# A change to a kernel

A Trainium2 kernel in raw Bass for eight cores. Each change is traced through the code before it is run; then its result is given, and at the end why.

## The inputs

From the reference program:

~~~python
kernel_name = 'mk_recurrent_d1_jaxref_2048_9c1908'
def setup_inputs(seed: int = 0):
    np.random.seed(seed)
    _w = jnp.asarray
    def _L0_attn_setup():
        import jax, jax.numpy as jnp
        import numpy as np
        B, T, FEATS, HEAD = (2, 2048, 2048, 16)
        DIM_HEAD = FEATS // HEAD
        EPS = float(jnp.finfo(jnp.float32).eps)
        def _rms_norm(u, g):
            return u * jax.lax.rsqrt(jnp.mean(u * u, axis=-1, keepdims=True) + EPS) * g
        key = jax.random.key(seed)
        kx, kw = jax.random.split(key)
        x = jax.random.normal(kx, (B, T, FEATS), dtype=jnp.float32)
        W = jax.random.normal(kw, (FEATS, FEATS), dtype=jnp.float32) / np.sqrt(FEATS)
        g1 = jnp.ones((DIM_HEAD,), dtype=jnp.float32)
        g2 = jnp.ones((DIM_HEAD,), dtype=jnp.float32)
        g3 = jnp.ones((DIM_HEAD,), dtype=jnp.float32)
        return {'x': x, 'W': W, 'g1': g1, 'g2': g2, 'g3': g3}
    _L0_attn_in = _L0_attn_setup()
    def _L0_ffn_setup():
        import jax, jax.numpy as jnp
        import numpy as np
        HIDDEN = 2048
        INTER = 8192
        B, S = (4, 1024)
        def _qmatmul(x, w_int8, scale):
            y = jnp.einsum('bsh,ho->bso', x, w_int8.astype(x.dtype))
            return y * scale
        key = jax.random.key(seed)
        ks = jax.random.split(key, 7)
        x = jax.random.normal(ks[0], (B, S, HIDDEN), dtype=jnp.float32)
        w_gate = jax.random.randint(ks[1], (HIDDEN, INTER), -128, 128, dtype=jnp.int32).astype(jnp.int8)
        w_up = jax.random.randint(ks[2], (HIDDEN, INTER), -128, 128, dtype=jnp.int32).astype(jnp.int8)
        w_down = jax.random.randint(ks[3], (INTER, HIDDEN), -128, 128, dtype=jnp.int32).astype(jnp.int8)
        s_gate = jax.random.uniform(ks[4], (INTER,), dtype=jnp.float32) * 0.02 + 0.001
        s_up = jax.random.uniform(ks[5], (INTER,), dtype=jnp.float32) * 0.02 + 0.001
        s_down = jax.random.uniform(ks[6], (HIDDEN,), dtype=jnp.float32) * 0.02 + 0.001
        return {'x': x, 'w_gate': w_gate, 'w_up': w_up, 'w_down': w_down, 's_gate': s_gate, 's_up': s_up, 's_down': s_down}
    _L0_ffn_in = _L0_ffn_setup()
    _d = {
        "L0_attn_x": _L0_attn_in["x"],
        "L0_attn_W": _L0_attn_in["W"],
        "L0_attn_g1": _L0_attn_in["g1"],
        "L0_attn_g2": _L0_attn_in["g2"],
        "L0_attn_g3": _L0_attn_in["g3"],
        "L0_ffn_w_gate": _L0_ffn_in["w_gate"],
        "L0_ffn_w_up": _L0_ffn_in["w_up"],
        "L0_ffn_w_down": _L0_ffn_in["w_down"],
        "L0_ffn_s_gate": _L0_ffn_in["s_gate"],
        "L0_ffn_s_up": _L0_ffn_in["s_up"],
        "L0_ffn_s_down": _L0_ffn_in["s_down"],
    }
    _x0 = _d["L0_attn_x"]
    _d["L0_attn_x"] = jax.random.normal(jax.random.fold_in(jax.random.key(seed), 1), (4, 2048, 2048), dtype=_x0.dtype)
    del _x0
    return _d
~~~

## The kernel

This version passes the check below. Parts that the changes do not touch are left out, as marked.

~~~python
import numpy as np
import ml_dtypes
import concourse.bass as bass
import concourse.mybir as mybir
from concourse.bass_utils import run_bass_kernel_spmd
from contextlib import ExitStack
F32 = mybir.dt.float32
BF16 = mybir.dt.bfloat16
I8 = mybir.dt.int8
AF = mybir.ActivationFunctionType
AX = mybir.AxisListType
ALU = mybir.AluOpType
KB = 1024
NTB = 16
NH = 16
NT = 2048
NC = 2048
ITOT = 8192
SEMAPHORES = (
    "small_in", "consts_set", "gq_set",
# ... lines 21 to 32 stand in the diff
def build():
    nc = bass.Bass("TRN2", target_bir_lowering=False)
    x_in = nc.dram_tensor("x_in", [NT, NC], F32, kind="ExternalInput")
    wt_in = nc.dram_tensor("wt_in", [NC, NC], F32, kind="ExternalInput")
    ws_in = nc.dram_tensor("ws_in", [NC, NC], F32, kind="ExternalInput")
    g1_in = nc.dram_tensor("g1_in", [128, 1], F32, kind="ExternalInput")
    g2_in = nc.dram_tensor("g2_in", [128, 1], F32, kind="ExternalInput")
    g3_in = nc.dram_tensor("g3_in", [128, 1], F32, kind="ExternalInput")
    wgu_in = nc.dram_tensor("wgu_in", [64, 128, 2, 16, 128], I8, kind="ExternalInput")
    wd_in = nc.dram_tensor("wd_in", [64, 128, 4, 512], I8, kind="ExternalInput")
    sg_in = nc.dram_tensor("sg_in", [128, 64], F32, kind="ExternalInput")
    su_in = nc.dram_tensor("su_in", [128, 64], F32, kind="ExternalInput")
# ... lines 45 to 61 stand in the diff
    sd_bc = sb("sd_bc", [128, 2048], F32, 0)
    xr_t = [sb(f"xr_t{i}", [128, 512], F32, 8 * KB + i * 2 * KB) for i in range(4)]
    s_sb = [sb(f"s_sb{i}", [128, 512], BF16, 16 * KB + i * KB) for i in range(4)]
    dsc = [sb(f"dsc{i}", [128, 512], F32, 20 * KB + i * 2 * KB) for i in range(2)]
    dsl = [sb(f"dsl{i}", [128, 512], F32, 24 * KB + i * 2 * KB) for i in range(2)]
    outs_t = [sb(f"outs_t{i}", [128, 512], F32, 28 * KB + i * 2 * KB) for i in range(2)]
    x_t = [sb(f"x_t{i}", [128, 2048], F32, o)
# ... lines 69 to 121 stand in the diff
            eng.nop().then_inc(stage[own], 1)
# ... lines 123 to 134 stand in the diff
                    if 4 * tb + grp >= 2:
                        t.wait_ge(sem["xnT_set"], xnT_count(tb, grp) - 2)
                    bank = 4 + grp % 2
                    for kk in range(4):
                        k = grp * 4 + kk
                        mm = t.matmul(
                            PS[:, bank * 512 + kk * 128: bank * 512 + (kk + 1) * 128],
                            xn_t[tb % 2][:, 128 * k:128 * (k + 1)], ident[:, :],
                            start=True, stop=True)
                    mm.then_inc(sem["xn_turned"], 1)
            def project(tb):
                t.wait_ge(sem["xnT_set"], 4 * tb + 4)
                for fh in range(2):
                    if tb >= 1:
                        t.wait_ge(sem["rn_set"], 2 * (tb - 1) + fh + 1)
                    pofs = fh * 1024
                    for k in range(16):
                        if tb == 0 and fh == 0 and k % 2 == 0:
                            t.wait_ge(wt_ld[(k // 2) % 2], 16 * (k // 4 + 1))
                        lhsT = (xnT_lo[:, k, 128 * tb:128 * (tb + 1)] if tb < 8
                                else xnT_t[tb % 2][:, k, :])
                        for n in range(2):
                            mm = t.matmul(
                                PS[:, pofs + 512 * n: pofs + 512 * (n + 1)], lhsT,
                                whT[:, k, 1024 * fh + 512 * n: 1024 * fh + 512 * (n + 1)],
                                start=(k == 0), stop=(k == 15))
                    mm.then_inc(sem["w_done"], 1)
            for tb in range(NTB + 1):
                if tb >= 1:
                    project(tb - 1)
                if tb < NTB:
# ... lines 166 to 247 stand in the diff
                pofs = (tb % 2) * 2048
# ... lines 249 to 262 stand in the diff
            join(t, "pe", 3)
            for u in range(128):
                blk, half = divmod(u, 2)
                pg = (u % 4) * 1024
                w = wgu[blk % 4]
                if half == 0:
                    t.wait_ge(wgu_ld[blk % 4], 16 * (blk // 4 + 1))
                if u >= 4:
                    t.wait_ge(sem["fuse_set"], u - 3)
                for k in range(16):
                    t.matmul(PS[:, pg:pg + 512], w[:, 0, k, :],
                             xnT_lo[:, k, 512 * half:512 * (half + 1)],
                             start=(k == 0), stop=(k == 15))
                for k in range(16):
                    mm = t.matmul(PS[:, pg + 512:pg + 1024], w[:, 1, k, :],
                                  xnT_lo[:, k, 512 * half:512 * (half + 1)],
                                  start=(k == 0), stop=(k == 15))
                mm.then_inc(sem["gu_done"], 1)
            for grp in range(64):
                oc, q = divmod(grp, 16)
                t.wait_ge(wd_ld[grp % 8], 16 * (grp // 8 + 1))
                if grp == 15:
                    t.wait_ge(sem["fuse_set"], 128)
                for rt in range(8):
                    if q == 0 and oc == 0:
                        t.wait_ge(sem["fuse_set"], 125 + rt // 2)
                    elif q == 0:
                        t.wait_ge(sem["dn_scaled"], 8 * (oc - 1) + rt + 1)
                    for u in range(4):
                        mm = t.matmul(PS[:, 512 * rt:512 * (rt + 1)],
                                      fuse[:, 4 * q + u, 128 * rt:128 * (rt + 1)],
                                      wdb[grp % 8][:, u, :],
                                      start=(q == 0 and u == 0), stop=(q == 15 and u == 3))
                    if q == 15:
                        mm.then_inc(sem["dn_done"], 1)
                    elif rt == 7:
# ... lines 299 to 308 stand in the diff
                v.wait_ge(sem["ln_stat"], 3 * tb + 1)
                v.tensor_mul(lnst[:, 3:4], lnst[:, 2:3], lnst[:, 2:3]).then_inc(sem["ln_stat"], 1)
                v.wait_ge(sem["ln_stat"], 3 * tb + 2)
                v.tensor_scalar(lnst[:, 4:5], lnst[:, 0:1], 1.0 / 2048.0,
                                lnst[:, 3:4], ALU.mult, ALU.subtract).then_inc(sem["ln_stat"], 1)
                v.wait_ge(sem["ln_rstd"], 2 * tb + 2)
                v.tensor_scalar(lnst[:, 6:7], lnst[:, 2:3], lnst[:, 5:6],
                                -1.0, ALU.mult, ALU.mult).then_inc(sem["ln_nmr"], 1)
            def norm(tb):
                for fh in range(2):
                    i = 2 * tb + fh
                    v.wait_ge(sem["w_sq"], i + 1)
                    v.reduce_sum(
                        rmsS[:, 8 * fh:8 * (fh + 1)],
                        bass.AP(PS, 3072, [[4096, 128], [128, 8], [1, 128]]),
# ... lines 324 to 330 stand in the diff
            for tb in range(NTB + 1):
                if tb < NTB:
                    stats(tb)
                if tb >= 1:
# ... lines 335 to 387 stand in the diff
                v.wait_ge(sem["s_done"], tb + 1)
                if tb >= 2:
                    v.wait_ge(s_st[tb % 2], 16 * (tb // 2))
                v.tensor_copy(s_stage[tb % 2][:, :],
                              PS[:, (tb % 2) * 2048:(tb % 2) * 2048 + 2048]).then_inc(sem["s_staged"], 1)
            v.wait_ge(sem["s_staged"], 8)
            join(v, "dve", 3)
            for u in range(128):
                blk, half = divmod(u, 2)
                pu = (u % 4) * 1024 + 512
                v.wait_ge(sem["gu_done"], u + 1)
                v.wait_ge(sem["silu_set"], u + 1)
                v.scalar_tensor_tensor(
                    fuse[:, blk, 512 * half:512 * (half + 1)], PS[:, pu:pu + 512],
                    suv[:, blk:blk + 1], silu_t[u % 2][:, :],
                    ALU.mult, ALU.mult).then_inc(sem["fuse_set"], 1)
            v.wait_ge(sem["sd_in"], 16)
            def scale_bank(i):
                oc, rt = divmod(i, 8)
# ... lines 407 to 409 left out
                v.tensor_tensor(dsc[i % 2][:, :], PS[:, 512 * rt:512 * (rt + 1)],
                                sd_bc[:, 512 * oc:512 * (oc + 1)],
                                ALU.mult).then_inc(sem["dn_scaled"], 1)
            def gate_and_add(i):
                v.wait_ge(sem["dn_silu"], i + 1)
                v.wait_ge(sb_ld[i % 4], 16 * (i // 4 + 1))
                v.tensor_tensor(dsc[i % 2][:, :], dsl[i % 2][:, :], s_sb[i % 4][:, :],
                                ALU.mult).then_inc(sem["dn_gated"], 1)
                v.wait_ge(xr_ld[i % 4], 16 * (i // 4 + 1))
                if i >= 2:
                    v.wait_ge(o_st[i % 2], 16 * (i // 2))
                v.wait_ge(sem["dn_gated"], i + 1)
                v.tensor_tensor(outs_t[i % 2][:, :], dsc[i % 2][:, :], xr_t[i % 4][:, :],
                                ALU.add).then_inc(sem["dn_out"], 1)
            for oc in range(4):
                scale_bank(8 * oc)
                for rt in range(8):
                    if rt < 7:
                        scale_bank(8 * oc + rt + 1)
# ... lines 429 to 435 stand in the diff
                    s.wait_ge(sem["ln_sums"], tb)
                    s.wait_ge(sem["ln_nmr"], tb)
                s.activation(xsq[:, :], x_t[tb % 3][:, :], AF.Square, bias=0.0, scale=1.0,
                             accum_out=lnst[:, 0:1]).then_inc(sem["ln_sq"], 1)
                s.wait_ge(sem["ln_sq"], tb + 1)
                s.activation(xsq[:, :], x_t[tb % 3][:, :], AF.Identity, bias=0.0, scale=1.0,
                             accum_out=lnst[:, 1:2]).then_inc(sem["ln_sums"], 1)
                s.wait_ge(sem["ln_stat"], 3 * tb + 3)
                s.activation(lnst[:, 5:6], lnst[:, 4:5], AF.Ln,
                             bias=consts[:, C_EPSLN:C_EPSLN + 1], scale=1.0).then_inc(sem["ln_rstd"], 1)
                s.wait_ge(sem["ln_rstd"], 2 * tb + 1)
                s.activation(lnst[:, 5:6], lnst[:, 5:6], AF.Exp, bias=0.0,
                             scale=consts[:, C_NHALF:C_NHALF + 1]).then_inc(sem["ln_rstd"], 1)
# ... lines 449 to 452 left out
                s.activation(xn_t[tb % 2][:, :], x_t[tb % 3][:, :], AF.Identity,
                             bias=lnst[:, 6:7], scale=lnst[:, 5:6]).then_inc(sem["xn_set"], 1)
            def squares(tb):
                for fh in range(2):
                    i = 2 * tb + fh
# ... lines 458 to 460 left out
                    s.activation(
                        bass.AP(PS, 3072, [[4096, 128], [1, 1024]]),
                        bass.AP(PS, fh * 1024, [[4096, 128], [1, 1024]]),
                        AF.Square, bias=0.0, scale=1.0).then_inc(sem["w_sq"], 1)
# ... lines 465 to 467 left out
                    s.activation(rsv[:, 8 * fh:8 * (fh + 1)], rmsS[:, 8 * fh:8 * (fh + 1)], AF.Ln,
                                 bias=consts[:, C_EPSRMS:C_EPSRMS + 1],
                                 scale=consts[:, C_I128:C_I128 + 1]).then_inc(sem["w_rs"], 1)
                    s.wait_ge(sem["w_rs"], 2 * i + 1)
                    s.activation(rsv[:, 8 * fh:8 * (fh + 1)], rsv[:, 8 * fh:8 * (fh + 1)], AF.Exp,
                                 bias=0.0, scale=consts[:, C_NHALF:C_NHALF + 1]).then_inc(sem["w_rs"], 1)
            def copy_xnT(tb):
                if tb >= 10:
                    s.wait_ge(sem["w_done"], 2 * (tb - 1))
                for grp in range(4):
                    bank = 4 + grp % 2
                    s.wait_ge(sem["xn_turned"], 4 * tb + grp + 1)
                    dst = (xnT_lo[:, 4 * grp:4 * (grp + 1), 128 * tb:128 * (tb + 1)] if tb < 8
                           else xnT_t[tb % 2][:, 4 * grp:4 * (grp + 1), :])
                    s.copy(dst, PS[:, bank * 512:(bank + 1) * 512]).then_inc(sem["xnT_set"], 1)
            for tb in range(NTB + 1):
                if tb < NTB:
                    layernorm(tb)
                if tb >= 1:
                    squares(tb - 1)
                if tb < NTB:
                    copy_xnT(tb)
# ... lines 490 to 531 stand in the diff
                blk = u // 2
                pg = (u % 4) * 1024
                s.wait_ge(sem["gu_done"], u + 1)
                if u >= 2:
                    s.wait_ge(sem["fuse_set"], u - 1)
                s.activation(silu_t[u % 2][:, :], PS[:, pg:pg + 512], AF.Silu,
                             bias=0.0, scale=sgv[:, blk:blk + 1]).then_inc(sem["silu_set"], 1)
            for i in range(32):
                s.wait_ge(sem["dn_scaled"], i + 1)
                if i >= 2:
                    s.wait_ge(sem["dn_gated"], i - 1)
                s.activation(dsl[i % 2][:, :], dsc[i % 2][:, :], AF.Silu,
                             bias=0.0, scale=1.0).then_inc(sem["dn_silu"], 1)
        @block.sync
        def sp_queue(y):
            y.dma_start(out=gv[:, 0:1], in_=g1_in.ap()).then_inc(sem["small_in"], 16)
            y.dma_start(out=gv[:, 1:2], in_=g2_in.ap()).then_inc(sem["small_in"], 16)
# ... lines 549 to 554 stand in the diff
                    y.wait_ge(sem["xn_set"], tb - 2)
                y.dma_start(out=x_t[tb % 3][:, :],
                            in_=x_in[128 * tb:128 * (tb + 1), :]).then_inc(x_ld[tb % 3], 16)
# ... lines 558 to 563 stand in the diff
                y.dma_start(out=s_dram[128 * tb:128 * (tb + 1), :],
                            in_=s_stage[tb % 2][:, :]).then_inc(s_st[tb % 2], 16)
            y.wait_ge(s_st[0], 64)
            y.wait_ge(s_st[1], 64)
            join(y, "sp", 3)
            y.wait_ge(sem["gu_done"], 128)
            y.dma_start(out=sd_bc[:, :],
                        in_=bass.AP(sd_in, 0, [[0, 128], [1, 2048]])).then_inc(sem["sd_in"], 16)
            def load_x_and_s(i):
                oc, rt = divmod(i, 8)
                y.dma_start(out=xr_t[i % 4][:, :],
# ... lines 575 to 581 left out
            for i in range(32):
                oc, rt = divmod(i, 8)
                y.wait_ge(sem["dn_out"], i + 1)
                y.dma_start(out=out_hbm[128 * rt:128 * (rt + 1), 512 * oc:512 * (oc + 1)],
                            in_=outs_t[i % 2][:, :]).then_inc(o_st[i % 2], 16)
                if i + 4 < 32:
                    load_x_and_s(i + 4)
            y.wait_ge(o_st[0], 256)
            y.wait_ge(o_st[1], 256)
        @block.gpsimd
        def pool(g):
            g.memset(consts[:, C_EPSLN:C_EPSLN + 1], 1e-5).then_inc(sem["consts_set"], 1)
# ... lines 594 to 603 stand in the diff
                g.dma_start(out=whT[:, 2 * kk:2 * kk + 2, :],
                            in_=wt_in[256 * kk:256 * (kk + 1), :].rearrange(
                                "(k p) c -> p k c", k=2)).then_inc(wt_ld[kk % 2], 16)
# ... lines 607 to 623 stand in the diff
                    g.wait_ge(sem["gu_done"], 2 * (blk - 3))
                    g.wait_ge(wgu_ld[blk % 4], 16 * (blk // 4))
                g.dma_start(out=wgu[blk % 4][:, :, :, :],
                            in_=wgu_in[blk, :, :, :, :]).then_inc(wgu_ld[blk % 4], 16)
            for grp in range(64):
                if grp < 8:
                    g.wait_ge(sem["gu_done"], 2 * (61 + grp // 2))
                else:
                    seen = grp - 7
                    g.wait_ge(sem["dn_group"], seen - seen // 16)
                    if seen % 16 == 0:
                        g.wait_ge(sem["dn_done"], seen // 2)
                    g.wait_ge(wd_ld[grp % 8], 16 * (grp // 8))
                g.dma_start(out=wdb[grp % 8][:, :, :],
                            in_=wd_in[grp, :, :, :]).then_inc(wd_ld[grp % 8], 16)
# ... lines 639 to 644 left out
def kernel(L0_attn_x, L0_attn_W, L0_attn_g1, L0_attn_g2, L0_attn_g3,
# ... lines 646 to 665 left out
    ident = np.eye(128).astype(ml_dtypes.bfloat16)
    common = {
        "wt_in": wt, "ws_in": W, "g1_in": g1, "g2_in": g2, "g3_in": g3,
        "wgu_in": wgu, "wd_in": wd4, "sg_in": sgv, "su_in": suv,
        "sd_in": sd, "id_in": ident,
    }
    in_maps = []
    for c in range(8):
# ... lines 674 to 676 left out
        else:
            xc = np.ascontiguousarray(np.concatenate([x[b][1024:], x[b][:1024]], axis=0))
# ... lines 679 to 686 left out
~~~

## The check

Each version is built for the chip and then run in the instruction-level simulator with its race detector on. The run must end, and the outputs must be finite and agree with the reference within bounds. A version can fail by a data race, a semaphore race, a deadlock, NaN or inf, wrong values, a read of memory that it has not written, or a refusal by the build. The simulator fills memory that was never written with NaN and refuses most reads of bytes that still belong to an earlier tile.

## Change 1, to the kernel above

~~~diff
--- before.py
+++ after.py
@@ -21,12 +21,11 @@
     "x_in0", "x_in1", "x_in2", "wt_lo", "wt_hi",
     "ln_sq", "ln_sums", "ln_stat", "ln_rstd", "ln_nmr", "xn_set", "xn_turned", "xnT_set",
     "w_done", "w_sq", "w_red", "w_rs", "rn_set",
-    "rn_turned", "rnT_set", "rnTq_set", "att_done", "exp_done",
-    "emb_set", "emf_set", "eng_set", "lns_set", "nm_diff", "nmu_set",
-    "cs_done", "vv2_set", "y1_done", "cs_copied", "cs_scaled", "s_own", "s_all", "rs_set",
-    "fcol_set", "fbf_set", "vv1_set", "f_turned", "frow_set", "fbc_done", "fbc_set",
-    "scy1_set", "y2_done", "scy2_set", "y_set",
-    "ws_lo_in", "ws_hi_in", "s_done", "s_staged", "s_out0", "s_out1",
+    "shift_max", "shift_set",
+    "rnT_in0", "rnT_in1", "rnTq_set", "att_done", "exp_done",
+    "cs_done", "cs_copied", "s_all", "rs_set", "f_out", "f_in", "vv1_set",
+    "y1_done", "y1s_set", "y2_done", "y_set",
+    "s_done", "s_staged", "s_out0", "s_out1",
     "sd_in", "gu_done", "silu_set", "fuse_set",
     "dn_group", "dn_done", "dn_scaled", "dn_silu", "dn_gated", "dn_out",
 )
@@ -45,17 +44,16 @@
     sd_in = nc.dram_tensor("sd_in", [1, NC], F32, kind="ExternalInput")
     id_in = nc.dram_tensor("id_in", [128, 128], BF16, kind="ExternalInput")
     out_hbm = nc.dram_tensor("out", [1024, NC], F32, kind="ExternalOutput")
+    f_dram = nc.dram_tensor("f_dram", [NH, 1024], F32, kind="Internal")
     s_dram = nc.dram_tensor("s_dram", [1024, NC], BF16, kind="Internal")
     base = (nc.sbuf_base + 31) & ~31
     def sb(name, shape, dtype, off):
         return nc.alloc_sbuf_tensor_at(name, shape, dtype, offset=base + off)
     xnT_lo = sb("xnT_lo", [128, 16, 1024], BF16, 0)
-    whT = sb("whT", [128, 16, 2048], BF16, 32 * KB)
-    Ei = sb("Ei", [128, 16, 1024], BF16, 32 * KB)
-    ws_hi = sb("ws_hi", [128, 8, 2048], BF16, 32 * KB)
-    y_st = sb("y_st", [128, 16, 1024], BF16, 64 * KB)
+    rn = sb("rn", [128, 16, 2048], BF16, 32 * KB)
+    whT = sb("whT", [128, 16, 2048], BF16, 96 * KB)
+    E = sb("E", [128, 24, 1024], BF16, 96 * KB)
     fuse = sb("fuse", [128, 64, 1024], BF16, 32 * KB)
-    rn = sb("rn", [128, 16, 2048], BF16, 96 * KB)
     wgu = [sb(f"wgu{i}", [128, 2, 16, 128], BF16, 160 * KB + i * 8 * KB) for i in range(4)]
     wdb = [sb(f"wdb{i}", [128, 4, 512], BF16, 160 * KB + i * 4 * KB) for i in range(8)]
     silu_t = [sb(f"silu_t{i}", [128, 512], F32, 192 * KB + 2 * KB * i) for i in range(2)]
@@ -69,53 +67,47 @@
            for i, o in enumerate((160 * KB, 168 * KB, 192 * KB))]
     xn_t = [sb(f"xn_t{i}", [128, 2048], BF16, 176 * KB + i * 4 * KB) for i in range(2)]
     xnT_t = [sb(f"xnT_t{i}", [128, 16, 128], BF16, 184 * KB + i * 4 * KB) for i in range(2)]
-    rnT = sb("rnT", [128, 2048], BF16, 160 * KB)
-    rnTq = sb("rnTq", [128, 2048], BF16, 164 * KB)
-    vv1 = sb("vv1", [128, 16, 128], BF16, 168 * KB)
-    vv2 = sb("vv2", [128, 16, 128], BF16, 172 * KB)
-    escr = sb("escr", [128, 1024], BF16, 176 * KB)
-    frow = sb("frow", [1, 1024], BF16, 178 * KB)
-    scY1 = sb("scY1", [128, 1024], F32, 180 * KB)
-    scY2 = sb("scY2", [128, 1024], F32, 184 * KB)
-    f_bc = sb("f_bc", [128, 1024], F32, 188 * KB)
-    ws_lo = sb("ws_lo", [128, 8, 2048], BF16, 160 * KB)
+    rnT = [sb(f"rnT{i}", [128, 16, 128], BF16, 144 * KB + i * 4 * KB) for i in range(2)]
+    rnTq = [sb(f"rnTq{i}", [128, 16, 128], BF16, 152 * KB + i * 4 * KB) for i in range(2)]
+    vv1 = sb("vv1", [128, 16, 128], BF16, 160 * KB)
+    escr = sb("escr", [128, 1024], BF16, 164 * KB)
+    f_bc = sb("f_bc", [128, 1024], F32, 168 * KB)
+    y1s = sb("y1s", [128, 1024], F32, 172 * KB)
+    ws = [sb(f"ws{i}", [128, 2048], BF16, o * KB) for i, o in enumerate(
+        (176, 180, 184, 188, 192, 196, 128, 132, 136, 140, 144, 148, 152, 156, 164, 203))]
     xsq = sb("xsq", [128, 2048], BF16, 203 * KB)
-    s_stage = [sb(f"s_stage{i}", [128, 2048], BF16, 192 * KB + i * 4 * KB) for i in range(2)]
+    s_stage = [sb(f"s_stage{i}", [128, 2048], BF16, 96 * KB + i * 4 * KB) for i in range(2)]
     sml = 200 * KB
     consts = sb("consts", [128, 8], F32, sml)
     gv = sb("gv", [128, 4], F32, sml + 64)
     lnst = sb("lnst", [128, 8], F32, sml + 128)
-    nM = sb("nM", [128, 16], F32, sml + 192)
-    S1 = sb("S1", [128, 16], F32, sml + 256)
-    S2 = sb("S2", [128, 16], F32, sml + 320)
-    Sc = sb("Sc", [128, 16], F32, sml + 384)
-    rS = sb("rS", [128, 16], F32, sml + 448)
-    eMf = sb("eMf", [128, 16], F32, sml + 512)
-    eNg = sb("eNg", [128, 16], F32, sml + 576)
-    eMb = sb("eMb", [128, 16], BF16, sml + 640)
-    cs_sb = sb("cs_sb", [128, 8], F32, sml + 704)
-    fcol = sb("fcol", [128, 8], F32, sml + 768)
-    fbf = sb("fbf", [128, 8], BF16, sml + 832)
+    S1 = [sb(f"S1_{i}", [128, 16], F32, sml + 192 + 64 * i) for i in range(2)]
+    S2 = [sb(f"S2_{i}", [128, 16], F32, sml + 320 + 64 * i) for i in range(2)]
+    Sc = sb("Sc", [128, 16], F32, sml + 448)
+    rS = sb("rS", [128, 16], F32, sml + 512)
+    shift = sb("shift", [128, 2], F32, sml + 576)
+    ones_c = sb("ones_c", [128, 1], BF16, sml + 640)
     rmsS = sb("rmsS", [128, 16], F32, sml + 896)
     rsv = sb("rsv", [128, 16], F32, sml + 960)
     sgv = sb("sgv", [128, 64], F32, sml + 1024)
     suv = sb("suv", [128, 64], F32, sml + 1280)
     ident = sb("ident", [128, 128], BF16, sml + 1536)
-    ones1 = sb("ones1", [1, 128], BF16, sml + 1792)
-    nMu = sb("nMu", [128, 16], F32, sml + 2688)
-    C_EPSLN, C_EPSRMS, C_NHALF, C_I128, C_NEG1 = range(5)
+    gr1 = sb("gr1", [128, 128], F32, sml + 1792)
+    gr2 = sb("gr2", [128, 128], F32, sml + 2304)
+    C_EPSLN, C_EPSRMS, C_NHALF, C_I128 = range(4)
     with ExitStack() as ctx:
         PS = ctx.enter_context(nc.psum_tensor("PS", [128, 4096], F32))
         sem = {n: ctx.enter_context(nc.semaphore(n)) for n in SEMAPHORES}
         stage = {e: ctx.enter_context(nc.semaphore("stage_" + e)) for e in ("pe", "dve", "act", "sp", "pool")}
         x_ld = [sem["x_in0"], sem["x_in1"], sem["x_in2"]]
         wt_ld = [sem["wt_lo"], sem["wt_hi"]]
-        ws_ld = [sem["ws_lo_in"], sem["ws_hi_in"]]
+        ws_ld = [ctx.enter_context(nc.semaphore(f"ws_in{i}")) for i in range(16)]
         wgu_ld = [ctx.enter_context(nc.semaphore(f"wgu_in{i}")) for i in range(4)]
         wd_ld = [ctx.enter_context(nc.semaphore(f"wd_in{i}")) for i in range(8)]
         xr_ld = [ctx.enter_context(nc.semaphore(f"xr_in{i}")) for i in range(4)]
         sb_ld = [ctx.enter_context(nc.semaphore(f"sb_in{i}")) for i in range(4)]
         o_st = [ctx.enter_context(nc.semaphore(f"out_st{i}")) for i in range(2)]
+        rnT_ld = [sem["rnT_in0"], sem["rnT_in1"]]
         s_st = [sem["s_out0"], sem["s_out1"]]
         block = ctx.enter_context(nc.Block())
         def join(eng, own, n):
@@ -123,12 +115,23 @@
             for e in stage:
                 if e != own:
                     eng.wait_ge(stage[e], n)
+        SLOTS = 24
+        def row_block(row):
+            return (row + 8) % 16
+        def slot_of(s):
+            if s < 16:
+                return 8 + s // 2, 8 * (s % 2)
+            return s - 16, 0
+        def e_slot(h, row):
+            return (16 * h + row) % 24
+        def y_before(s):
+            return 3 * s - 2 * min(max(s - 17, 0), 4)
         def xnT_count(tb, grp):
             return 4 * tb + grp + 1
         @block.tensor
         def pe(t):
-            t.wait_ge(sem["small_in"], 96)
-            t.wait_ge(sem["consts_set"], 8)
+            t.wait_ge(sem["small_in"], 128)
+            t.wait_ge(sem["consts_set"], 6)
             def turn_xn(tb):
                 t.wait_ge(sem["xn_set"], tb + 1)
                 for grp in range(4):
@@ -166,82 +169,57 @@
                     turn_xn(tb)
             t.wait_ge(sem["w_done"], 32)
             join(t, "pe", 1)
+            def y_matmul(h, m):
+                row, n = divmod(m % 32, 2)
+                if m == 0:
+                    t.wait_ge(sem["cs_copied"], h + 1)
+                    if h == NH - 1:
+                        t.wait_ge(sem["exp_done"], SLOTS * NH)
+                if m == 32:
+                    t.wait_ge(sem["vv1_set"], h + 1)
+                    if h >= 1:
+                        t.wait_ge(sem["y_set"], h)
+                Eh = E[:, e_slot(h, row), 512 * n:512 * (n + 1)]
+                if m < 32:
+                    mm = t.matmul(PS[:, 2048 + 512 * n:2560 + 512 * n],
+                                  rn[:, h, 128 * row_block(row):128 * (row_block(row) + 1)], Eh,
+                                  start=(row == 0), stop=(row == 15))
+                    if m == 31:
+                        mm.then_inc(sem["y1_done"], 1)
+                else:
+                    mm = t.matmul(PS[:, 3072 + 512 * n:3584 + 512 * n],
+                                  vv1[:, row_block(row), :], Eh,
+                                  start=(row == 0), stop=(row == 15))
+                    if m == 63:
+                        mm.then_inc(sem["y2_done"], 1)
             for h in range(NH):
-                for grp in range(4):
-                    if 4 * h + grp >= 2:
-                        t.wait_ge(sem["rnT_set"], 4 * h + grp - 1)
-                    if h >= 1:
-                        if grp % 2 == 1:
-                            t.wait_ge(sem["cs_copied"], h)
-                        else:
-                            t.wait_ge(sem["exp_done"], 16 * h)
-                    bank = 4 if grp % 2 == 0 else 7
-                    for kk in range(4):
-                        jc = grp * 4 + kk
+                t.wait_ge(sem["rnTq_set"], h + 1)
+                for s in range(SLOTS):
+                    if SLOTS * h + s >= 2:
+                        t.wait_ge(sem["exp_done"], SLOTS * h + s - 1)
+                    rb, first = slot_of(s)
+                    for n in range(2):
                         mm = t.matmul(
-                            PS[:, bank * 512 + kk * 128: bank * 512 + (kk + 1) * 128],
-                            rn[:, jc, 128 * h:128 * (h + 1)], ident[:, :],
-                            start=True, stop=True)
-                    mm.then_inc(sem["rn_turned"], 1)
-                t.wait_ge(sem["rnTq_set"], h + 1)
-                for rb in range(16):
-                    width = 1024 if rb < 8 else 2048
-                    pofs = (rb % 2) * width
-                    if rb == 0 and h >= 1:
-                        t.wait_ge(sem["scy1_set"], h)
-                    elif rb == 1 and h >= 1:
-                        t.wait_ge(sem["scy2_set"], h)
-                    elif rb == 8:
-                        t.wait_ge(sem["exp_done"], 16 * h + 8)
-                    elif rb == 9:
-                        t.wait_ge(sem["exp_done"], 16 * h + 8)
-                        if h >= 1:
-                            t.wait_ge(sem["fbc_set"], h)
-                        t.wait_ge(sem["rnT_set"], 4 * h + 4)
-                    elif rb >= 2:
-                        t.wait_ge(sem["exp_done"], 16 * h + rb - 1)
-                    for n in range(width // 512):
-                        mm = t.matmul(
-                            PS[:, pofs + 512 * n: pofs + 512 * (n + 1)],
-                            rnTq[:, 128 * rb:128 * (rb + 1)],
-                            rnT[:, 512 * n:512 * (n + 1)],
+                            PS[:, 1024 * (s % 2) + 512 * n:1024 * (s % 2) + 512 * (n + 1)],
+                            rnTq[h % 2][:, rb, :],
+                            rnT[h % 2][:, first + 4 * n:first + 4 * (n + 1), :],
                             start=True, stop=True)
                     mm.then_inc(sem["att_done"], 1)
-                t.wait_ge(sem["emb_set"], h + 1)
-                for jb in range(8):
-                    for rb in range(8, 16):
-                        mm = t.matmul(
-                            PS[:, 3584 + jb:3584 + jb + 1],
-                            Ei[:, rb, 128 * jb:128 * (jb + 1)],
-                            eMb[:, rb:rb + 1],
-                            start=(rb == 8), stop=(rb == 15))
-                mm.then_inc(sem["cs_done"], 1)
-                t.wait_ge(sem["vv2_set"], h + 1)
-                t.wait_ge(sem["exp_done"], 16 * h + 16)
-                for rb in range(16):
-                    for n in range(2):
-                        mm = t.matmul(PS[:, 512 * n:512 * (n + 1)],
-                                      vv2[:, rb, :], Ei[:, rb, 512 * n:512 * (n + 1)],
-                                      start=(rb == 0), stop=(rb == 15))
-                mm.then_inc(sem["y1_done"], 1)
-                t.wait_ge(sem["fbf_set"], h + 1)
-                for jb in range(8):
-                    mm = t.matmul(
-                        PS[0:1, 2560 + 128 * jb:2560 + 128 * (jb + 1)],
-                        fbf[:, jb:jb + 1], ident[:, :], start=True, stop=True)
-                mm.then_inc(sem["f_turned"], 1)
-                t.wait_ge(sem["frow_set"], h + 1)
-                t.matmul(PS[:, 2560:3072], ones1[0:1, :], frow[0:1, 0:512],
-                         start=True, stop=True)
-                t.matmul(PS[:, 3072:3584], ones1[0:1, :], frow[0:1, 512:1024],
-                         start=True, stop=True).then_inc(sem["fbc_done"], 1)
-                t.wait_ge(sem["vv1_set"], h + 1)
-                for rb in range(16):
-                    for n in range(2):
-                        mm = t.matmul(PS[:, 1024 + 512 * n:1024 + 512 * (n + 1)],
-                                      vv1[:, rb, :], Ei[:, rb, 512 * n:512 * (n + 1)],
-                                      start=(rb == 0), stop=(rb == 15))
-                mm.then_inc(sem["y2_done"], 1)
+                    if 17 <= s <= 20:
+                        if s == 17 and h >= 1:
+                            t.wait_ge(sem["y1s_set"], h)
+                        for jb in range(2 * (s - 17), 2 * (s - 16)):
+                            for row in range(8):
+                                mm = t.matmul(PS[:, 2048 + jb:2049 + jb],
+                                              E[:, e_slot(h, row), 128 * jb:128 * (jb + 1)],
+                                              ones_c[:, :], start=(row == 0), stop=(row == 7))
+                        if s == 20:
+                            mm.then_inc(sem["cs_done"], 1)
+                    if h >= 1:
+                        for m in range(y_before(s), y_before(s + 1)):
+                            y_matmul(h - 1, m)
+            for m in range(64):
+                y_matmul(NH - 1, m)
             t.wait_ge(sem["y2_done"], NH)
             join(t, "pe", 2)
             for tb in range(8):
@@ -249,14 +227,13 @@
                 if tb >= 2:
                     t.wait_ge(sem["s_staged"], tb - 1)
                 for fc in range(16):
-                    if tb == 0 and fc % 2 == 0:
-                        t.wait_ge(ws_ld[(fc // 2) % 2], 16 * (fc // 4 + 1))
-                    lhsT = y_st[:, fc, 128 * tb:128 * (tb + 1)]
-                    rhs_t = ws_lo if fc < 8 else ws_hi
+                    if tb == 0:
+                        t.wait_ge(ws_ld[fc], 16)
+                    lhsT = rn[:, fc, 128 * tb:128 * (tb + 1)]
                     for n in range(4):
                         mm = t.matmul(
                             PS[:, pofs + 512 * n:pofs + 512 * (n + 1)],
-                            lhsT, rhs_t[:, fc % 8, 512 * n:512 * (n + 1)],
+                            lhsT, ws[fc][:, 512 * n:512 * (n + 1)],
                             start=(fc == 0), stop=(fc == 15))
                 mm.then_inc(sem["s_done"], 1)
             t.wait_ge(sem["s_done"], 8)
@@ -299,10 +276,22 @@
                         mm.then_inc(sem["dn_group"], 1)
         @block.vector
         def dve(v):
-            v.wait_ge(sem["small_in"], 96)
+            v.wait_ge(sem["small_in"], 128)
             v.tensor_mul(gv[:, 2:3], gv[:, 0:1], gv[:, 1:2]).then_inc(sem["gq_set"], 1)
             v.wait_ge(sem["gq_set"], 1)
             v.tensor_scalar_mul(gv[:, 2:3], gv[:, 2:3], 0.08838834764831843).then_inc(sem["gq_set"], 1)
+            v.tensor_mul(gr1[:, :], gr1[:, :], gr2[:, :]).then_inc(sem["shift_max"], 1)
+            v.wait_ge(sem["shift_max"], 1)
+            v.tensor_scalar_mul(gr2[:, :], gr1[:, :], -1.0).then_inc(sem["shift_max"], 1)
+            v.wait_ge(sem["shift_max"], 2)
+            v.tensor_tensor(gr1[:, :], gr1[:, :], gr2[:, :], ALU.max).then_inc(sem["shift_max"], 1)
+            v.wait_ge(sem["shift_max"], 3)
+            v.reduce_max(shift[:, 0:1], gr1[:, :], axis=AX.X).then_inc(sem["shift_max"], 1)
+            v.wait_ge(sem["shift_max"], 4)
+            v.tensor_scalar(shift[:, 0:1], shift[:, 0:1], -(128.0 ** 0.5), 64.0,
+                            ALU.mult, ALU.add).then_inc(sem["shift_set"], 1)
+            v.wait_ge(sem["shift_set"], 1)
+            v.tensor_scalar_min(shift[:, 1:2], shift[:, 0:1], 0.0).then_inc(sem["shift_set"], 1)
             def stats(tb):
                 v.wait_ge(sem["ln_sums"], tb + 1)
                 v.tensor_scalar_mul(lnst[:, 2:3], lnst[:, 1:2], 1.0 / 2048.0).then_inc(sem["ln_stat"], 1)
@@ -324,7 +313,7 @@
                         axis=AX.X).then_inc(sem["w_red"], 1)
                     v.wait_ge(sem["w_rs"], 2 * i + 2)
                     v.tensor_tensor(
-                        bass.AP(rn, tb * 2048 + fh * 1024, [[32768, 128], [128, 8], [1, 128]]),
+                        bass.AP(rn, 8 * fh * 2048 + tb * 128, [[32768, 128], [2048, 8], [1, 128]]),
                         bass.AP(PS, fh * 1024, [[4096, 128], [128, 8], [1, 128]]),
                         bass.AP(rsv, 8 * fh, [[16, 128], [1, 8], [0, 128]]),
                         ALU.mult).then_inc(sem["rn_set"], 1)
@@ -335,53 +324,51 @@
                     norm(tb - 1)
             v.wait_ge(sem["rn_set"], 32)
             join(v, "dve", 1)
-            for h in range(NH):
-                v.wait_ge(sem["rnT_set"], 4 * h + 4)
-                v.tensor_scalar_mul(rnTq[:, :], rnT[:, :], gv[:, 2:3]).then_inc(sem["rnTq_set"], 1)
-                v.wait_ge(sem["lns_set"], h + 1)
-                v.tensor_sub(nM[:, :], nMu[:, :], nM[:, :]).then_inc(sem["nm_diff"], 1)
-                v.wait_ge(sem["nm_diff"], h + 1)
-                v.tensor_scalar_min(nMu[:, :], nM[:, :], 0.0).then_inc(sem["nmu_set"], 1)
-                v.wait_ge(sem["emf_set"], h + 1)
-                for rb in range(16):
-                    op = v.tensor_scalar_mul(vv2[:, rb, :], rn[:, rb, 128 * h:128 * (h + 1)],
-                                             eMf[:, rb:rb + 1])
-                op.then_inc(sem["vv2_set"], 1)
-                v.wait_ge(sem["cs_done"], h + 1)
-                v.wait_ge(sem["eng_set"], h + 1)
-                v.tensor_copy(cs_sb[:, :], PS[:, 3584:3592]).then_inc(sem["cs_copied"], 1)
+            def turned_and_scaled(h):
+                v.wait_ge(rnT_ld[h % 2], 16 * (h // 2 + 1))
+                v.tensor_scalar_mul(rnTq[h % 2][:, :, :], rnT[h % 2][:, :, :],
+                                    gv[:, 2:3]).then_inc(sem["rnTq_set"], 1)
+            def sums_and_values(h):
+                v.wait_ge(sem["exp_done"], SLOTS * (h + 1))
                 v.wait_ge(sem["cs_copied"], h + 1)
-                v.tensor_mul(cs_sb[:, :], cs_sb[:, :], eNg[:, 0:8]).then_inc(sem["cs_scaled"], 1)
-                v.wait_ge(sem["cs_scaled"], h + 1)
-                v.tensor_add(Sc[:, 0:8], S1[:, 0:8], cs_sb[:, :]).then_inc(sem["s_own"], 1)
-                v.tensor_add(Sc[:, 8:16], S1[:, 8:16], S2[:, 8:16]).then_inc(sem["s_all"], 1)
-                v.wait_ge(sem["s_own"], h + 1)
+                v.tensor_add(Sc[:, :], S1[h % 2][:, :], S2[h % 2][:, :]).then_inc(sem["s_all"], 1)
                 v.wait_ge(sem["s_all"], h + 1)
+                if h >= 1:
+                    v.wait_ge(sem["f_out"], 16 * h)
                 v.reciprocal(rS[:, :], Sc[:, :]).then_inc(sem["rs_set"], 1)
                 v.wait_ge(sem["rs_set"], h + 1)
-                v.tensor_mul(fcol[:, :], eNg[:, 0:8], rS[:, 0:8]).then_inc(sem["fcol_set"], 1)
-                v.wait_ge(sem["fcol_set"], h + 1)
-                v.tensor_copy(fbf[:, :], fcol[:, :]).then_inc(sem["fbf_set"], 1)
+                v.tensor_tensor(vv1[:, :, :],
+                                bass.AP(rn, h * 2048, [[32768, 128], [128, 16], [1, 128]]),
+                                bass.AP(rS, 0, [[16, 128], [1, 16], [0, 128]]),
+                                ALU.mult).then_inc(sem["vv1_set"], 1)
+            def row_part(h):
+                v.wait_ge(sem["f_in"], 16 * (h + 1))
+                v.wait_ge(sem["y1_done"], h + 1)
+                v.scalar_tensor_tensor(
+                    bass.AP(y1s, 0, [[1024, 128], [128, 8], [1, 128]]),
+                    bass.AP(PS, 2048, [[4096, 128], [128, 8], [1, 128]]), gv[:, 3:4],
+                    bass.AP(f_bc, 0, [[1024, 128], [1, 8], [8, 128]]),
+                    ALU.mult, ALU.mult).then_inc(sem["y1s_set"], 1)
+            def column_part(h):
+                v.wait_ge(sem["y1s_set"], h + 1)
+                v.wait_ge(sem["y2_done"], h + 1)
+                v.scalar_tensor_tensor(
+                    rn[:, h, 0:1024], PS[:, 3072:4096], gv[:, 3:4], y1s[:, :],
+                    ALU.mult, ALU.add).then_inc(sem["y_set"], 1)
+            turned_and_scaled(0)
+            for h in range(NH + 1):
                 if h >= 1:
-                    v.wait_ge(sem["y2_done"], h)
-                for rb in range(16):
-                    op = v.tensor_scalar_mul(vv1[:, rb, :], rn[:, rb, 128 * h:128 * (h + 1)],
-                                             rS[:, rb:rb + 1])
-                op.then_inc(sem["vv1_set"], 1)
-                v.wait_ge(sem["f_turned"], h + 1)
-                v.tensor_copy(frow[:, :], PS[0:1, 2560:3584]).then_inc(sem["frow_set"], 1)
-                v.wait_ge(sem["fbc_done"], h + 1)
-                v.tensor_copy(f_bc[:, :], PS[:, 2560:3584]).then_inc(sem["fbc_set"], 1)
-                v.wait_ge(sem["fbc_set"], h + 1)
-                v.wait_ge(sem["y1_done"], h + 1)
-                v.tensor_tensor(scY1[:, :], PS[:, 0:1024], f_bc[:, :],
-                                ALU.mult).then_inc(sem["scy1_set"], 1)
-                v.wait_ge(sem["scy1_set"], h + 1)
-                v.wait_ge(sem["y2_done"], h + 1)
-                v.tensor_tensor(scY2[:, :], scY1[:, :], PS[:, 1024:2048],
-                                ALU.add).then_inc(sem["scy2_set"], 1)
-                v.wait_ge(sem["scy2_set"], h + 1)
-                v.tensor_scalar_mul(y_st[:, h, :], scY2[:, :], gv[:, 3:4]).then_inc(sem["y_set"], 1)
+                    sums_and_values(h - 1)
+                    row_part(h - 1)
+                if h < NH:
+                    v.wait_ge(sem["cs_done"], h + 1)
+                    v.tensor_copy(S2[h % 2][:, 0:8], PS[:, 2048:2056]).then_inc(sem["cs_copied"], 1)
+                if h + 1 < NH:
+                    if h >= 1:
+                        v.wait_ge(sem["att_done"], SLOTS * h)
+                    turned_and_scaled(h + 1)
+                if h >= 1:
+                    column_part(h - 1)
             v.wait_ge(sem["y_set"], NH)
             join(v, "dve", 2)
             for tb in range(8):
@@ -429,7 +416,7 @@
                     gate_and_add(8 * oc + rt)
         @block.scalar
         def act(s):
-            s.wait_ge(sem["consts_set"], 8)
+            s.wait_ge(sem["consts_set"], 6)
             def layernorm(tb):
                 s.wait_ge(x_ld[tb % 3], 16 * (tb // 3 + 1))
                 if tb >= 1:
@@ -490,42 +477,19 @@
             s.wait_ge(sem["xnT_set"], 64)
             s.wait_ge(sem["w_rs"], 64)
             join(s, "act", 1)
+            s.wait_ge(sem["shift_set"], 2)
             for h in range(NH):
-                if h >= 1:
-                    s.wait_ge(sem["y2_done"], h)
-                for grp in range(4):
-                    bank = 4 if grp % 2 == 0 else 7
-                    s.wait_ge(sem["rn_turned"], 4 * h + grp + 1)
-                    s.copy(rnT[:, 512 * grp:512 * (grp + 1)],
-                           PS[:, bank * 512:(bank + 1) * 512]).then_inc(sem["rnT_set"], 1)
-                if h >= 1:
-                    s.wait_ge(sem["s_all"], h)
-                    s.wait_ge(sem["nmu_set"], h)
-                for rb in range(16):
-                    pofs = (rb % 2) * (1024 if rb < 8 else 2048)
-                    s.wait_ge(sem["att_done"], 16 * h + rb + 1)
-                    own = s.activation(
-                        Ei[:, rb, :], PS[:, pofs:pofs + 1024], AF.Exp,
-                        bias=nMu[:, rb:rb + 1], scale=1.0, accum_out=S1[:, rb:rb + 1])
-                    if rb < 8:
-                        own.then_inc(sem["exp_done"], 1)
-                        continue
-                    if rb > 8:
-                        s.wait_ge(sem["exp_done"], 16 * h + rb)
-                    s.activation(
-                        escr[:, :], PS[:, pofs + 1024:pofs + 2048], AF.Exp,
-                        bias=nMu[:, rb:rb + 1], scale=1.0,
-                        accum_out=S2[:, rb:rb + 1]).then_inc(sem["exp_done"], 1)
-                s.activation(eMb[:, :], nMu[:, :], AF.Exp, bias=0.0,
-                             scale=consts[:, C_NEG1:C_NEG1 + 1]).then_inc(sem["emb_set"], 1)
-                s.activation(eMf[:, :], nMu[:, :], AF.Exp, bias=0.0,
-                             scale=consts[:, C_NEG1:C_NEG1 + 1]).then_inc(sem["emf_set"], 1)
-                s.activation(eNg[:, :], nMu[:, :], AF.Exp, bias=0.0,
-                             scale=1.0).then_inc(sem["eng_set"], 1)
-                s.wait_ge(sem["exp_done"], 16 * h + 16)
-                s.activation(nM[:, :], S1[:, :], AF.Ln, bias=0.0,
-                             scale=1.0).then_inc(sem["lns_set"], 1)
-            s.wait_ge(sem["lns_set"], NH)
+                for sl in range(SLOTS):
+                    rb, first = slot_of(sl)
+                    s.wait_ge(sem["att_done"], SLOTS * h + sl + 1)
+                    if first:
+                        dst, total = escr[:, :], S2[h % 2][:, rb:rb + 1]
+                    else:
+                        dst, total = E[:, e_slot(h, (rb + 8) % 16), :], S1[h % 2][:, rb:rb + 1]
+                    s.activation(dst, PS[:, 1024 * (sl % 2):1024 * (sl % 2 + 1)], AF.Exp,
+                                 bias=shift[:, 1:2], scale=1.0,
+                                 accum_out=total).then_inc(sem["exp_done"], 1)
+            s.wait_ge(sem["exp_done"], SLOTS * NH)
             join(s, "act", 2)
             join(s, "act", 3)
             for u in range(128):
@@ -549,6 +513,8 @@
             y.dma_start(out=gv[:, 3:4], in_=g3_in.ap()).then_inc(sem["small_in"], 16)
             y.dma_start(out=sgv[:, :], in_=sg_in.ap()).then_inc(sem["small_in"], 16)
             y.dma_start(out=suv[:, :], in_=su_in.ap()).then_inc(sem["small_in"], 16)
+            y.dma_start(out=gr1[:, :], in_=bass.AP(g1_in, 0, [[0, 128], [1, 128]])).then_inc(sem["small_in"], 16)
+            y.dma_start(out=gr2[:, :], in_=bass.AP(g2_in, 0, [[0, 128], [1, 128]])).then_inc(sem["small_in"], 16)
             y.dma_start(out=ident[:, :], in_=id_in.ap()).then_inc(sem["small_in"], 16)
             for tb in range(NTB):
                 if tb >= 3:
@@ -558,6 +524,26 @@
             for i in range(3):
                 y.wait_ge(x_ld[i], 16 * ((NTB - i + 2) // 3))
             join(y, "sp", 1)
+            def turn(h):
+                y.dma_start_transpose(
+                    out=rnT[h % 2][:, :, :], in_=rn[:, h, :]).then_inc(rnT_ld[h % 2], 16)
+            turn(0)
+            for h in range(NH + 1):
+                if h >= 1:
+                    y.wait_ge(sem["rs_set"], h)
+                    y.dma_start(out=bass.AP(f_dram, 1024 * (h - 1), [[8, 128], [1, 8]]),
+                                in_=rS[:, 0:8]).then_inc(sem["f_out"], 16)
+                    y.wait_ge(sem["f_out"], 16 * h)
+                    if h >= 2:
+                        y.wait_ge(sem["y1s_set"], h - 1)
+                    y.dma_start(out=f_bc[:, :],
+                                in_=bass.AP(f_dram, 1024 * (h - 1),
+                                            [[0, 128], [1, 1024]])).then_inc(sem["f_in"], 16)
+                if h + 1 < NH:
+                    if h >= 1:
+                        y.wait_ge(sem["att_done"], SLOTS * h)
+                    turn(h + 1)
+            y.wait_ge(sem["f_in"], 16 * NH)
             join(y, "sp", 2)
             for tb in range(8):
                 y.wait_ge(sem["s_staged"], tb + 1)
@@ -594,10 +580,8 @@
             g.memset(consts[:, C_EPSRMS:C_EPSRMS + 1], 1.1920928955078125e-07).then_inc(sem["consts_set"], 1)
             g.memset(consts[:, C_NHALF:C_NHALF + 1], -0.5).then_inc(sem["consts_set"], 1)
             g.memset(consts[:, C_I128:C_I128 + 1], 1.0 / 128.0).then_inc(sem["consts_set"], 1)
-            g.memset(consts[:, C_NEG1:C_NEG1 + 1], -1.0).then_inc(sem["consts_set"], 1)
-            g.memset(ones1[:, :], 1.0).then_inc(sem["consts_set"], 1)
+            g.memset(ones_c[:, :], 1.0).then_inc(sem["consts_set"], 1)
             g.memset(lnst[:, :], 0.0).then_inc(sem["consts_set"], 1)
-            g.memset(nMu[:, :], 0.0).then_inc(sem["consts_set"], 1)
             for kk in range(8):
                 if kk >= 2:
                     g.wait_ge(wt_ld[kk % 2], 16 * (kk // 2))
@@ -607,17 +591,20 @@
             g.wait_ge(wt_ld[0], 64)
             g.wait_ge(wt_ld[1], 64)
             join(g, "pool", 1)
+            for fc in range(16):
+                if fc < 6:
+                    if fc >= 1:
+                        g.wait_ge(sem["y_set"], 2 * fc)
+                elif fc == 6:
+                    g.wait_ge(sem["y_set"], NH - 1)
+                    g.wait_ge(sem["att_done"], SLOTS * NH)
+                elif fc == 14:
+                    g.wait_ge(sem["exp_done"], SLOTS * NH)
+                g.dma_start(out=ws[fc][:, :],
+                            in_=ws_in[128 * fc:128 * (fc + 1), :]).then_inc(ws_ld[fc], 16)
+            for fc in range(16):
+                g.wait_ge(ws_ld[fc], 16)
             join(g, "pool", 2)
-            for kk in range(8):
-                dst = ws_lo if kk < 4 else ws_hi
-                ko = 2 * (kk % 4)
-                if kk >= 2:
-                    g.wait_ge(ws_ld[kk % 2], 16 * (kk // 2))
-                g.dma_start(out=dst[:, ko:ko + 2, :],
-                            in_=ws_in[256 * kk:256 * (kk + 1), :].rearrange(
-                                "(k p) c -> p k c", k=2)).then_inc(ws_ld[kk % 2], 16)
-            g.wait_ge(ws_ld[0], 64)
-            g.wait_ge(ws_ld[1], 64)
             join(g, "pool", 3)
             for blk in range(64):
                 if blk >= 4:
~~~

### Trace

1. Hunks in order.
 - SEMAPHORES: old attention names leave; `shift_*`, `rnT_in*`, `f_out`, `f_in`, `y1s_set` enter.
 - Tensors: `f_dram` is new; `rn` moves to 32K, `whT` and `E` (24 slots) to 96K; `rnT`/`rnTq` pairs at 144K to 160K; `vv1`, `escr`, `f_bc`, `y1s` at 160K to 176K; 16 `ws` tiles; `s_stage` at 96K; small tiles redone.
 - PE: attention is 24 slots per head in banks 0-3, y1 in banks 4-5, y2 in 6-7, column sums in bank 4; the last projection reads `rn` and `ws[fc]`.
 - DVE: shift set-up, `norm` writes head-major `rn`, new per-head functions.
 - ACT: one exp per slot. SP: two broadcasts, transposes, `f` through DRAM. Pool: memsets cut, `ws` loads moved into attention.

2. Initial counts. `small_in` has g1, g2, g3, sg, su, gr1, gr2, ident: 8 x 16 = 128. `consts_set` has four constants, `ones_c`, `lnst`: 6. Both match the waits.

3. Small tiles past `sml`: S1 192-320, S2 320-448, Sc 448-512, rS 512-576, shift 576-584, ones_c 640, rmsS 896, rsv 960, sgv 1024, suv 1280, ident 1536-1792, gr1 1792-2304, gr2 2304-2816. This ends below 3072, where `xsq` starts; `xsq` still ends at 207K. No overlap.

4. Shift: each dependent DVE operation has its `shift_max` or `shift_set` wait. With g = 1 it is min(-11.3 + 64, 0) = 0. Scores reach at most about 11.3, and exp gives about 8e4, which is finite.

5. Layout of `rn`. `8*fh*2048 + tb*128` with steps 2048 and 1 gives `rn[:, 8fh+j, 128tb+d]`. `turn(h)` takes `rn[:, h, :]`, giving (d, block, token) in `rnT`. It is bf16, 128 partitions, SBUF destination, issued from SP, which the Trainium skill's DMA page requires; only one queue transposes, so its two-stream corruption does not apply. How the builder maps the 3-D output is not printed; block-wise is the natural reading. The rhs `rnT[...][:, first+4n:first+4n+4, :]` is also 3-D against a 512-wide output, with equal element counts.

6. Arithmetic. Slots 0-15 give blocks 8-15, `first` 0 then 8; slots 16-23 give blocks 0-7, `first` 0. S1 fills 16 columns, S2[8:16] comes from ACT, S2[0:8] from column sums over rows 0-7 (blocks 8-15). The scores are symmetric (g1·g2 weighting), so those are the missing halves. `f_dram` receives rS[p,j] at 8p+j, and `row_part` reads f_bc at j + 8p for token 128j+p. It agrees.

7. Do the column sums read finished E? At s=17 PE has waited `exp_done >= 24h+16`, so slots 0-15 are complete. Bank 4 held y1 of head h-1: m=31 falls in s=10 (m 30, 31, 32), and s=17 waits `y1s_set >= h`. The next y1 write, m=0, waits `cs_copied`. Each column group starts and stops before the next, so cleared bits cost nothing.

8. Does the E ring overwrite live rows? For h=1, rows 0-7 use slots 16-23, free. Rows 8-15 use slots 0-7, head 0's rows 0-7. ACT at sl=16+r waits for the attention increment of that slot, so `y_before(16+r)` y matmuls precede it: 48, 51, 52, 53, 54, 55, 58, 61. The last reader of row r is m=33+2r, so 34+2r are needed: 34 through 48. All are covered. PE completes matmuls in program order, as the skill's TensorE page states. For h=2, rows 0-7 use slots 8-15, head 0's rows 8-15, whose readers ended in head 1 by m=63 (`y_before(24)`=64). Row 15 of head h-1 is read at m=30, s=10, after `exp_done >= 24h+9`.

9. The removed wait before the `escr` write: can two ACT writes to `escr` overlap? Slot 3 waits `att_done`, produced after PE waited `exp_done >= 24h+2`, so slot 1 had finished. The pair is ordered through PE. S1 and S2 for h+2 need `rnTq_set` from DVE after `sums_and_values(h)`.

10. PSUM banks 0-3: slot s waits for exp of slot s-2, also over the head boundary. Banks 6-7: m=32 waits `y_set >= h`. `vv1` is rewritten in DVE iteration h after `column_part(h-2)` saw `y2_done >= h-1`. `y1s`: `row_part(h)` follows `column_part(h-1)`; the strict FIFO DVE has itself waited on the later `s_all` and `rs_set` in between.

11. `rnT`/`rnTq`: `turn(h+1)` and `turned_and_scaled(h+1)` wait `att_done >= 24h`, so head h-1 has released the buffer. `rnT_ld[0]` goes 16, 32; turn(2) is issued after DVE passed 16. `f_out`: SP waits 16h before reading DRAM, and DVE waits it before overwriting `rS`. `f_bc` reload waits `y1s_set >= h-1`. `f_in` increments are one at a time, each after the prior consumer.

12. Cycle search for head h: PE needs `rnTq_set h+1`, made in DVE iteration h-1 before `column_part(h-2)`. At s=10 m=31 gives `y1_done`, m=32 needs `vv1_set h`, from `sums(h-1)`, before `row_part`. At s=17 PE needs `y1s_set h`, needing `f_in`, needing `rs_set h`; none needs a later PE slot. DVE then gets `cs_done` from s=20. The tail: m=0 needs `cs_copied` 16 and `exp_done` 384; m=32 needs `y_set` 15, from DVE iteration 15. No cycle.

13. Overwrites of `rn[:, h, 0:1024]`: the readers are `turn(h)`, `vv1` and y1 of head h, all before `y2_done h+1`. No other head reads those bytes.

14. `ws` loads: tiles 0-5 at 176K-200K touch only dead stage-1 tiles. Tiles 6-9 (128K-144K) are E slots 16-23: head 15 uses slots 0-15 (240 mod 24 = 0), head 14 slots 8-23, released by `y_set >= 15`. Tiles 10-13 cover `rnT`/`rnTq`, released by `att_done >= 384`. Tile 14 covers `escr` after `exp_done >= 384`; tile 15 covers dead `xsq`. The fp32-to-bf16 cast is on GpSimd, as required. `s_stage` covers E slots 0-1 after join 2; join 3 closes before `fuse`.

15. Operands: `scalar_tensor_tensor` has one PSUM input each time, and fp32 or bf16 outputs are in SBUF. The riskiest access is the E ring reuse at slots 16-23, closed by `y_before` of at least 34+2r before each `att_done`. What remains is how the builder takes the transpose and the 3-D moving operand. The forecast is a pass.

Verdict before the run: it passes the check (chance of passing: 80 in 100).

### Result

The version passed the check. It also gave the right result on a Trainium2 chip.

## Why change 1 passed

A near version failed with a semaphore race:

~~~text
SemaphoreRace: DVE (I-12083) waits for semaphore $123 rnT_in >= 16, which can be met by SP (I-15039) (incremented it to 16) and also by SP (I-15040) (incremented it to 32): on hardware the wait may pass after either.
~~~

From that version to this one:

~~~diff
--- before.py
+++ after.py
@@ -23,5 +23,5 @@
     "w_done", "w_sq", "w_red", "w_rs", "rn_set",
     "shift_max", "shift_set",
-    "rnT_in", "rnTq_set", "att_done", "exp_done",
+    "rnT_in0", "rnT_in1", "rnTq_set", "att_done", "exp_done",
     "cs_done", "cs_copied", "s_all", "rs_set", "f_out", "f_in", "vv1_set",
     "y1_done", "y1s_set", "y2_done", "y_set",
@@ -108,4 +108,5 @@
         sb_ld = [ctx.enter_context(nc.semaphore(f"sb_in{i}")) for i in range(4)]
         o_st = [ctx.enter_context(nc.semaphore(f"out_st{i}")) for i in range(2)]
+        rnT_ld = [sem["rnT_in0"], sem["rnT_in1"]]
         s_st = [sem["s_out0"], sem["s_out1"]]
         block = ctx.enter_context(nc.Block())
@@ -325,5 +326,5 @@
             join(v, "dve", 1)
             def turned_and_scaled(h):
-                v.wait_ge(sem["rnT_in"], 16 * (h + 1))
+                v.wait_ge(rnT_ld[h % 2], 16 * (h // 2 + 1))
                 v.tensor_scalar_mul(rnTq[h % 2][:, :, :], rnT[h % 2][:, :, :],
                                     gv[:, 2:3]).then_inc(sem["rnTq_set"], 1)
@@ -526,5 +527,5 @@
             def turn(h):
                 y.dma_start_transpose(
-                    out=rnT[h % 2][:, :, :], in_=rn[:, h, :]).then_inc(sem["rnT_in"], 16)
+                    out=rnT[h % 2][:, :, :], in_=rn[:, h, :]).then_inc(rnT_ld[h % 2], 16)
             turn(0)
             for h in range(NH + 1):
~~~

The easiest place to break is the start of attention. SP issues `turn(0)` and then, in its first loop trip, `turn(1)`: the `att_done` wait stands under `if h >= 1`, so nothing separates the two transposes. In the near version both raised `rnT_in`, and DVE's first wait was `16 * (h + 1)`, or 16. The message says that wait can be met by the SP increment to 16 or by the one to 32. Only `turn` raises `rnT_in`, by 16 for each call, and SP issues the calls in program order, with `turn(2)` behind its wait for `att_done >= 24`, so the two SP instructions are `turn(0)` and `turn(1)`. The rule is in the message, and the Trainium skill's DMA page gives the reason: increments of two in-flight DMAs on one semaphore mix, so a threshold can be met before the first transfer has fully landed.

Here `.then_inc(rnT_ld[h % 2], 16)` and `v.wait_ge(rnT_ld[h % 2], 16 * (h // 2 + 1))` put `turn(0)` on `rnT_in0` and `turn(1)` on `rnT_in1`. Each wait for 16 then has one possible source. `turn(2)` reuses `rnT_in0`, but SP first waits `att_done >= 24`. PE reaches 24 only after `rnTq_set >= 1`, which DVE increments after its own wait for 16. The same chain, `att_done >= SLOTS * h`, orders every later turn of the same parity.

The trace in hindsight. The forecast was right. Step 11 decided it: it put `turn(2)` after "DVE passed 16" on `rnT_ld[0]`. It did not remark that `turn(0)` and `turn(1)` are in flight together, which is why there are two semaphores. Step 15 called the E ring the riskiest access; its counts hold (at least 34+2r needed, 48 to 61 present).

Step 14 is false in "`s_stage` covers E slots 0-1": one slot is 1024 bf16, or 2 KiB, and `s_stage` takes 8 KiB from 96K, so it covers slots 0-3. All are free after join 2, so nothing changes.

Step 5 guessed the block-wise output of the transpose, and step 15 left that and the 3-D moving operand open. The correct result, on the chip as well, settles both.

To carry over. When a change double-buffers a DMA load, check whether two loads can be in flight on one semaphore; if so, give each buffer its own, and confirm that each reuse of a semaphore is issued after the consumer's earlier wait has passed or after the increments that this wait counted.
